# A change to a kernel

A Trainium2 kernel in raw Bass. Each change is traced through the code before it is run; then its result is given, and at the end why.

## The inputs

From the reference program:

~~~python
kernel_name = 'mk_hybrid_d1_jaxref_r8_c53c1b'
~~~

The reference program's inputs, by name, type and shape:

~~~text
L0_attn_a_input_tensor: float32 [8, 256, 128]
L0_attn_a_qkv_weight: float32 [384, 128]
L0_attn_a_qkv_bias: float32 [384]
L0_attn_a_out_weight: float32 [128, 128]
L0_attn_a_out_bias: float32 [128]
L0_attn_b_Wkqv: float32 [16, 128, 264]
L0_attn_b_bkqv: float32 [16, 264]
L0_attn_b_Wp: float32 [128, 128]
L0_attn_b_bp: float32 [128]
L0_ffn_router_w: float32 [8, 128]
L0_ffn_router_b: float32 [8]
L0_ffn_gate_w: float32 [8, 512, 128]
L0_ffn_up_w: float32 [8, 512, 128]
L0_ffn_down_w: float32 [8, 128, 512]
~~~

## The kernel

This version passes the check below. Parts that the changes do not touch are left out, as marked.

~~~python
from contextlib import ExitStack
import concourse.bass as bass
from concourse import mybir
ALU = mybir.AluOpType
ACT = mybir.ActivationFunctionType
AX_X = mybir.AxisListType.X
F32 = mybir.dt.float32
F32R = mybir.dt.float32r
BF16 = mybir.dt.bfloat16
I32 = mybir.dt.int32
U32 = mybir.dt.uint32
P = 128
BATCH, SEQ, D = 8, 256, 128
TILES = BATCH * SEQ // P
CH = SEQ // P
HEADS, DH = 16, 8
GROUPS = 4
QUAD = 32
VCOLS = 16
EXPERTS, TOPK, FF = 8, 2, 512
FCH = FF // P
SLOT_TILES = TILES * TOPK + EXPERTS
LN_EPS = 1e-5
MASKED = -1.0e30
# ... lines 25 to 31 left out
def behind(eng, sem, value):
    if isinstance(value, int) and value <= 0:
        return
    eng.wait_ge(sem, value)
def layer_norm_stats(nc, sem, x_res, mean_var, stats, rstd, work):
    moments, std_in, std_out, rstd_done = sem("moments"), sem("std_in"), sem("std_out"), sem("rstd_done")
    stats_done = sem("stats_done")
    with nc.Block() as block:
        @block.vector
# ... lines 41 to 47 stand in the diff
                dve.bn_aggr(mean_var[:, t, :], stats[:, t, :]).then_inc(moments, 1)
            dve.wait_ge(moments, TILES)
            dve.tensor_scalar(rstd, mean_var[:, :, 1], LN_EPS, None, ALU.add).then_inc(std_in, 1)
            dve.wait_ge(std_out, 1)
            dve.reciprocal(rstd, rstd).then_inc(rstd_done, 1)
            if "vector" in work:
                work["vector"](dve)
        @block.scalar
        def _(act):
            if "scalar_first" in work:
                work["scalar_first"](act)
            act.wait_ge(std_in, 1)
            act.activation(rstd, rstd, ACT.Sqrt).then_inc(std_out, 1)
            if "scalar" in work:
                work["scalar"](act)
# ... lines 63 to 69 stand in the diff
        tag = "c" if causal else "a"
        def sb(name, shape, dt):
            return ctx.enter_context(nc.sbuf_tensor(f"{tag}_{name}", shape, dt))
        def sem(name):
            return kept.enter_context(nc.semaphore(f"{tag}_{name}"))
# ... lines 75 to 87 stand in the diff
                sp.dma_start(dst[:, :], weights[name]).then_inc(loaded, 16)
        if causal:
            with (nc.sbuf_tensor("c_wqT", [P, HEADS, P], F32) as wqT, nc.sbuf_tensor("c_wkT", [P, HEADS, P], F32) as wkT,
                  nc.sbuf_tensor("c_bq", [P, HEADS], F32) as bq, nc.sbuf_tensor("c_bk", [P, HEADS], F32) as bk,
                  nc.sbuf_tensor("c_bqk", [P, HEADS], F32) as bqk,
                  nc.psum_tensor("c_ps_m", [P, HEADS * P], F32) as ps_m, nc.psum_tensor("c_ps_c", [P, 512], F32) as ps_c):
                bqk_made, w_made = sem("bqk_made"), sem("w_made")
                def load_all(sp):
                    load(sp)
                    for dst, name in ((wqT[:, :, :], "wqT"), (wkT[:, :, :], "wkT"), (bq[:, :], "bq"), (bk[:, :], "bk")):
                        sp.dma_start(dst, weights[name]).then_inc(loaded, 16)
                def products(pe):
# ... lines 100 to 106 left out
                    pe.matmul(ps_c[:, 2 * HEADS:3 * HEADS], cst("ones"), bqk[:, :], start=True, stop=True).then_inc(w_made, 1)
                def bias_products(dve):
                    dve.wait_ge(loaded, 8 * 16)
                    dve.tensor_tensor(bqk[:, :], bq[:, :], bk[:, :], ALU.mult).then_inc(bqk_made, 1)
# ... lines 111 to 123 stand in the diff
                    "sync": load_all, "tensor": products, "vector_first": bias_products, "vector": lo_parts,
                    "scalar": hi_parts})
        else:
            with nc.sbuf_tensor("a_wqk", [P, WCOLS], F32) as wqk:
                def load_all(sp):
# ... lines 129 to 142 stand in the diff
        xn = sb("xn", [P, CH, P], F32)
        x_hi = [sb(f"x_hi{p}", [P, SEQ], F32R) for p in TWO]
        x_lo = [sb(f"x_lo{p}", [P, SEQ], F32R) for p in TWO]
        v_st = [sb(f"v_st{p}", [P, CH, HEADS, VCOLS], F32) for p in TWO]
        row_max = [sb(f"row_max{p}", [P, HEADS, CH], F32) for p in TWO]
        shift = [sb(f"shift{p}", [P, HEADS, CH], F32) for p in TWO]
# ... lines 149 to 152 left out
        ST_COLS = SEQ + P if causal else 2 * SEQ
        probs = sb("probs", [P, 8, ST_COLS], F32)
        if causal:
            t_hi = [sb(f"t_hi{p}", [P, HEADS, SEQ], F32R) for p in TWO]
            t_lo = [sb(f"t_lo{p}", [P, HEADS, SEQ], F32R) for p in TWO]
            neg_max = sb("neg_max", [HEADS, SEQ], F32R)
            u_row = [sb(f"u_row{p}", [P, CH, HEADS], F32) for p in TWO]
            pick = sb("pick", [HEADS, HEADS], F32R)
# ... lines 161 to 163 left out
            k_all = sb("k_all", [P, GROUPS, SEQ], F32)
            k_st = [sb(f"k_st{p}", [P, HEADS, SEQ], F32R) for p in TWO]
        def bank(name, n=1):
            return ctx.enter_context(nc.psum_tensor(f"{tag}_{name}", [P, 512 * n], F32))
        ps_s = [bank(f"ps_s{i}") for i in TWO]
        ps_st = [bank(f"ps_st{i}") for i in TWO]
        ps_o = bank("ps_o")
        ps_x = bank("ps_x")
        ps_p = [bank(f"ps_p{i}") for i in TWO]
        consts_set = sem("consts_set")
        xn_ready, xt_done, xhi_ready, xlo_ready = sem("xn_ready"), sem("xt_done"), sem("xhi_ready"), sem("xlo_ready")
        v_done, v_ready, bias_added = sem("v_done"), sem("v_ready"), sem("bias_added")
        proj_done, proj_hi, proj_lo = sem("proj_done"), sem("proj_hi"), sem("proj_lo")
        s_done, max_done, shift_ready, shift_t_done, shift_set = (
            sem("s_done"), sem("max_done"), sem("shift_ready"), sem("shift_t_done"), sem("shift_set"))
        st_done, exp_done, o_done, o_kept = sem("st_done"), sem("exp_done"), sem("o_done"), sem("o_kept")
        ot_done, rinv_done, att_done, att_t_done, att_t_kept, out_done, res_done = (
            sem("ot_done"), sem("rinv_done"), sem("att_done"), sem("att_t_done"), sem("att_t_kept"),
            sem("out_done"), sem("res_done"))
# ... lines 183 to 222 stand in the diff
                step(2 * pair + 2, 0, True, True, True)
                step(2 * pair + 3, 1, True, True, True)
            step(BATCH, 0, False, True, True)
# ... lines 226 to 232 stand in the diff
                for p in TWO:
                    pool.memset(v_st[p][:, :, :, DH:DH + 1], 1.0).then_inc(consts_set, 1)
                    pool.memset(v_st[p][:, :, :, DH + 1:VCOLS], 0.0).then_inc(consts_set, 1)
                def norm(b, p):
                    pool.wait_ge(xn_ready, b + 1)
                    for c in range(CH):
# ... lines 239 to 272 stand in the diff
                            h = 2 * u + r
                            dst, n, col = t_hi[p][:, h, :], P, h
                        elif u < 2:
                            dst, n, col = k_all[0:3 * QUAD, 2 * u + r, :].bitcast(F32R), 3 * QUAD, GROUPS + 2 * u + r
                        else:
                            dst, n, col = q_st[p][0:3 * QUAD, 2 * (u - 2) + r, :], 3 * QUAD, 2 * (u - 2) + r
                        last = act.activation(dst, src[0:n, :], ACT.Identity, bias=bias[0:n, col:col + 1])
                    last.then_inc(proj_hi, 1)
                def shifted(b, p, h):
# ... lines 282 to 289 stand in the diff
                def end(b, p, c, part, _):
# ... lines 291 to 298 stand in the diff
                if causal:
                    dve.tensor_copy(pick[:, :], ident[0:HEADS, 0:HEADS]).then_inc(consts_set, 1)
                else:
                    for p in TWO:
                        dve.memset(q_st[p][3 * QUAD:P, :, :].bitcast(F32), 0.0).then_inc(consts_set, 1)
                        dve.tensor_copy(k_st[p][3 * QUAD:P, :, :],
                                        cst("head")[3 * QUAD:P, :].unsqueeze(2).to_broadcast([QUAD, HEADS, SEQ])
                                        ).then_inc(consts_set, 1)
                def norm(b, p):
# ... lines 308 to 330 stand in the diff
                    dve.wait_ge(proj_hi, b * UNITS + u + 1)
                    for r in range(2):
                        src = ps_p[u % 2][:, r * SEQ:(r + 1) * SEQ]
                        if causal:
                            h = 2 * u + r
                            hi, lo, a, z, col = t_hi[p][:, h, :], t_lo[p][:, h, :], 0, P, h
                        elif u < 2:
                            a, z, col = 2 * QUAD, 3 * QUAD, GROUPS + 2 * u + r
                            hi = k_all[a:z, 2 * u + r, :].bitcast(F32R)
                            lo = hi
                        else:
                            a, z, col = QUAD, 2 * QUAD, 2 * (u - 2) + r
                            hi = q_st[p][a:z, 2 * (u - 2) + r, :]
                            lo = hi
# ... lines 345 to 357 stand in the diff
                        dve.tensor_reduce(row_max[p][:, h, 0:1], ps_s[h % 2][:, 0:P], AX_X, ALU.max)
                        dve.tensor_reduce(row_max[p][:, h, 1:2], ps_s[h % 2][:, P:P + SEQ], AX_X,
                                          ALU.max).then_inc(max_done, 1)
# ... lines 361 to 367 stand in the diff
                        dve.tensor_tensor(m_row[:, :, :], row_max[p][:, :, :], u, ALU.add).then_inc(m_done, 1)
                        dve.wait_ge(m_done, b + 1)
                        dve.tensor_tensor(shift[p][:, :, :], u, m_row[:, :, :], ALU.subtract).then_inc(shift_ready, 1)
                    else:
                        dve.tensor_scalar(shift[p][:, :, :], row_max[p][:, :, :], -1.0, None,
                                          ALU.mult).then_inc(shift_ready, 1)
# ... lines 374 to 383 stand in the diff
                    if part == 0:
                        dve.wait_ge(ot_done, n + 1)
                        o = ps_x[:, :].rearrange("p (h r) -> p h r", r=QUAD)
                        dve.reciprocal(r_inv[:, :], o[:, :, DH]).then_inc(rinv_done, 1)
                        dve.wait_ge(rinv_done, n + 1)
                        dve.tensor_tensor(att[:, :, :], o[:, :, 0:DH],
                                          r_inv[:, :].unsqueeze(2).to_broadcast([P, HEADS, DH]), ALU.mult
                                          ).then_inc(att_done, 1)
                    if part == 2:
# ... lines 393 to 400 stand in the diff
                def three(out, hi_l, lo_l, hi_r, lo_r, first=True, last=True):
                    pe.matmul(out, hi_l, hi_r, start=first, stop=False)
                    pe.matmul(out, hi_l, lo_r, start=False, stop=False)
# ... lines 404 to 422 stand in the diff
                    for r in range(2):
                        if causal:
                            cols, n = slice((2 * u + r) * P, (2 * u + r + 1) * P), P
                        else:
                            g = (GROUPS + 2 * u + r) if u < 2 else 2 * (u - 2) + r
                            cols, n = slice(g * 3 * QUAD, (g + 1) * 3 * QUAD), 3 * QUAD
# ... lines 429 to 431 left out
                def scores(b, p, h):
                    behind(pe, max_done, HEADS * b + h - 1)
                    out = ps_s[h % 2]
                    if causal:
                        pe.wait_ge(proj_lo, b * UNITS + h // 2 + 1)
                        pe.matmul(out[:, 0:P], t_hi[p][:, h, 0:P], x_hi[p][:, 0:P], start=True, stop=False)
                        pe.matmul(out[:, 0:P], ident_bf, causal_bf, start=False, stop=True)
                        pe.matmul(out[:, P:P + SEQ], t_hi[p][:, h, P:SEQ], x_hi[p][:, :], start=True, stop=False)
# ... lines 440 to 475 stand in the diff
                                             q_st[p][:, h // 4, :], start=True, stop=True)
                    last.then_inc(st_done, 1)
                def values(b, p, g):
                    n = GROUPS * b + g
                    pe.wait_ge(probs_ready, 4 * (n + 1))
                    pe.wait_ge(v_ready, b + 1)
# ... lines 482 to 492 left out
                def end(b, p, c, part, i):
                    n = CH * b + c
                    if part == 0:
                        pe.wait_ge(o_kept, GROUPS * (b + 1))
                        if c == 1:
                            pe.wait_ge(res_done, n)
# ... lines 499 to 505 stand in the diff
                        last.then_inc(ot_done, 1)
                    elif part == 1:
                        pe.wait_ge(att_done, n + 1)
                        pe.transpose(ps_x[:, 0:P], att[:, :, :].rearrange("p h d -> p (h d)"), ident).then_inc(att_t_done, 1)
# ... lines 510 to 517 stand in the diff
        def sb(name, shape, dt):
            return ctx.enter_context(nc.sbuf_tensor(f"m{layer}_{name}", shape, dt))
        def sem(name):
            return kept.enter_context(nc.semaphore(f"m{layer}_{name}"))
        layer_norm_stats(nc, sem, x_res, mean_var, stats, rstd[:, :], {})
# ... lines 523 to 526 left out
        with ExitStack() as rctx:
            def rb(name, shape, dt):
                return rctx.enter_context(nc.sbuf_tensor(f"m{layer}_{name}", shape, dt))
            xn = rb("xn", [P, TILES, P], F32)
# ... lines 531 to 618 left out
                def _(act):
                    for q in range(TILES // TPB):
                        act.wait_ge(xt_done, q + 1)
                        act.copy(xt[:, q * TPB:(q + 1) * TPB, :], ps_t[q][:, :].rearrange("p (t k) -> p t k", k=P)
                                 ).then_inc(xt_kept, 1)
                    act.wait_ge(gap_ready, 1)
                    act.activation(ex[:, :], drop[:, :], ACT.Exp).then_inc(ex_done, 1)
# ... lines 626 to 649 left out
                def _(pool):
                    if slots_zeroed is not None:
                        pool.wait_ge(slots_zeroed, 16)
                    pool.wait_ge(slots_ready, 1)
                    for t in range(TILES):
                        for k in range(TOPK):
                            pool.indirect_dma_start(
                                out=slots_dram[:, :], out_offset=bass.IndirectOffsetOnAxis(ap=slot_u[:, k, t:t + 1], axis=0),
                                in_=xn[:, t, :], in_offset=None).then_inc(sent, 16)
                    pool.wait_ge(sent, 16 * TILES * TOPK)
        with ExitStack() as ectx:
            def eb(name, shape, dt):
                return ectx.enter_context(nc.sbuf_tensor(f"m{layer}_{name}", shape, dt))
            TWO = range(2)
# ... lines 664 to 670 left out
            ps = [ectx.enter_context(nc.psum_tensor(f"m{layer}_ps{i}", [P, 512], F32)) for i in range(8)]
# ... lines 672 to 680 left out
                def _(sp):
                    def load(pair):
                        for p in TWO:
                            t = 2 * pair + p
                            behind(sp, t_done, t - 1)
                            sp.dma_start(xs[p][:, :], slots_dram[bass.ds(t * P, P), :]).then_inc(in_landed[p], 16)
                    load(0)
                    with sp.Fori(1, SLOT_TILES // 2) as pair:
                        load(pair)
# ... lines 690 to 729 left out
                def _(act):
                    def front(t, p):
                        act.wait_ge(t_done, t + 1)
                        behind(act, gu_done, t - 1)
                        act.copy(xs_hi[p][:, :], ps_x[:, 0:P]).then_inc(hi_ready, 1)
                    def middle(t, p):
                        act.wait_ge(gu_done, t + 1)
                        act.activation(act_g[p][:, :], ps_g[p][:, :], ACT.Silu).then_inc(silu_done, 1)
                    def back(t, p):
                        act.wait_ge(ht_done, t + 1)
                        act.copy(hid_t[p][:, :, :], ps_h[p][:, :].rearrange("p (f k) -> p f k", k=P)).then_inc(ht_kept, 1)
                    front(0, 0)
                    front(1, 1)
                    middle(0, 0)
                    back(0, 0)
                    with act.Fori(1, SLOT_TILES // 2) as pair:
                        for p in TWO:
                            t = 2 * pair + p
                            front(t, p)
                            middle(t - 1, 1 - p)
                            back(t - 1, 1 - p)
                    middle(SLOT_TILES - 1, 1)
                    back(SLOT_TILES - 1, 1)
# ... lines 753 to 781 left out
                def _(pool):
                    with pool.Fori(0, SLOT_TILES // 2) as pair:
                        for p in TWO:
                            t = 2 * pair + p
                            pool.wait_ge(y_kept, t + 1)
                            pool.dma_start(y_dram[bass.ds(t * P, P), :], ys[p][:, :]).then_inc(out_landed[p], 16)
                    for p in TWO:
                        pool.wait_ge(out_landed[p], 16 * (SLOT_TILES // 2))
        with ExitStack() as cctx:
# ... lines 791 to 793 left out
            with nc.Block() as block:
                @block.gpsimd
                def _(pool):
                    for t in range(TILES):
                        for k in range(TOPK):
                            pool.indirect_dma_start(
                                out=y[:, k, t, :], out_offset=None, in_=y_dram[:, :],
                                in_offset=bass.IndirectOffsetOnAxis(ap=slot_u[:, k, t:t + 1], axis=0)).then_inc(got[t // 4], 16)
                @block.vector
                def _(dve):
                    for t in range(TILES):
                        if t % 4 == 0:
                            dve.wait_ge(got[t // 4], 16 * TOPK * 4)
                        dve.scalar_tensor_tensor(out=x_res[:, t, :], in0=y[:, 0, t, :], scalar=gates[:, 0, t:t + 1],
                                                 in1=x_res[:, t, :], op0=ALU.mult, op1=ALU.add).then_inc(first_added, 1)
                    for t in range(TILES):
                        dve.wait_ge(first_added, t + 1)
                        dve.scalar_tensor_tensor(out=x_res[:, t, :], in0=y[:, 1, t, :], scalar=gates[:, 1, t:t + 1],
                                                 in1=x_res[:, t, :], op0=ALU.mult, op1=ALU.add).then_inc(second_added, 1)
def hybrid_kernel(nc, ins, out):
    with ExitStack() as ctx:
        def sb(name, shape, dt):
            return ctx.enter_context(nc.sbuf_tensor(name, shape, dt))
        def sem(name):
            return ctx.enter_context(nc.semaphore(name))
        x_res = sb("x_res", [P, TILES, P], F32)
        consts = sb("consts", [P, CONST_COLS], F32)
        mean_var = sb("mean_var", [P, TILES, 2], F32)
        stats = sb("stats", [P, TILES, 6], F32)
        rstd = sb("rstd", [P, TILES], F32)
        ones_bf, below_bf, ident_bf, causal_bf = (sb(n, [P, P], BF16) for n in ("ones_bf", "below_bf", "ident_bf", "causal_bf"))
        gate_w = [sb(f"gate_{n}", [P, EXPERTS, FF], F32R) for n in ("hi", "lo")]
        up_w = [sb(f"up_{n}", [P, EXPERTS, FF], F32R) for n in ("hi", "lo")]
        down_w = sb("down_w", [P, EXPERTS, FF], F32)
        router_w = sb("router_w", [P, EXPERTS], F32)
        router_b = sb("router_b", [P, EXPERTS], F32)
        slots_dram = nc.dram_tensor("slots_dram", (SLOT_TILES * P, D), F32, kind="Internal").ap()
        y_dram = nc.dram_tensor("y_dram", (SLOT_TILES * P, D), F32, kind="Internal").ap()
        slots_zeroed = sem("slots_zeroed")
# ... lines 833 to 842 stand in the diff
                    sp.dma_start(consts[:, :], ins["consts"]).then_inc(small, 16)
                    sp.dma_start(to_cast[:, :, :], ins["cast"]).then_inc(small, 16)
# ... lines 845 to 879 stand in the diff
        stored = sem("stored")
        with nc.Block() as block:
            @block.sync
            def _(sp):
                sp.dma_start(out.rearrange("(t p) d -> p t d", p=P), x_res[:, :, :]).then_inc(stored, 16)
                sp.wait_ge(stored, 16)
# ... lines 886 to 901 left out
    causal = np.where(i[None, :] <= i[:, None], 0.0, MASKED)
# ... lines 903 to 916 left out
    consts, cast = constants()
# ... lines 918 to 936 left out
    ins = {k: nc.dram_tensor(f"in_{k}", v.shape, mybir.dt.from_np(v.dtype), kind="ExternalInput").ap()
           for k, v in arrays.items()}
# ... lines 939 to 942 left out
~~~

## The check

Each version is built for the chip and then run in the instruction-level simulator with its race detector on. The run must end, and the outputs must be finite and agree with the reference within bounds. A version can fail by a data race, a semaphore race, a deadlock, NaN or inf, wrong values, a read of memory that it has not written, or a refusal by the build. The simulator fills memory that was never written with NaN and refuses most reads of bytes that still belong to an earlier tile.

## Change 1, to the kernel above

~~~diff
--- before.py
+++ after.py
@@ -41,7 +41,7 @@
         def _(dve):
             if "vector_first" in work:
                 work["vector_first"](dve)
-            with dve.Fori(0, TILES) as t:
+            for t in range(TILES):
                 dve.bn_stats(stats[:, t, :], x_res[:, t, :]).then_inc(stats_done, 1)
             dve.wait_ge(stats_done, TILES)
             for t in range(TILES):
@@ -63,7 +63,7 @@
         for name in ("sync", "gpsimd", "tensor"):
             if name in work:
                 {"sync": block.sync, "gpsimd": block.gpsimd, "tensor": block.tensor}[name](work[name])
-def attention(nc, kept, causal, x_res, mean_var, rstd, stats, cst, ident, ident_bf, causal_bf, weights):
+def attention(nc, kept, causal, x_res, mean_var, rstd, stats, cst, ident, ident_bf, causal_bf, weights, split_w=None):
     scale = float((D if causal else DH) ** -0.5)
     UNITS = HEADS // 2 if causal else 4
     with ExitStack() as ctx:
@@ -75,13 +75,13 @@
         WCOLS = HEADS * P if causal else 2 * GROUPS * 3 * QUAD
         w_hi = sb("w_hi", [P, WCOLS], F32R)
         w_lo = sb("w_lo", [P, WCOLS], F32R)
-        wv_hi, wv_lo = sb("wv_hi", [P, P], F32R), sb("wv_lo", [P, P], F32R)
+        V_COLS = P + HEADS if causal else P
+        wv_hi, wv_lo = sb("wv_hi", [P, V_COLS], F32R), sb("wv_lo", [P, V_COLS], F32R)
         wv, wo = sb("wv", [P, P], F32), sb("wo", [P, P], F32)
         bv, bo = sb("bv", [P, P], F32), sb("bo", [P, P], F32)
         bias = sb("bias", [P, HEADS], F32)
         if causal:
             u_bias = sb("u_bias", [P, HEADS], F32)
-            wu_hi, wu_lo = sb("wu_hi", [P, HEADS], F32R), sb("wu_lo", [P, HEADS], F32R)
         loaded, hi_made = sem("loaded"), sem("hi_made")
         def load(sp):
             for dst, name in ((wv, "wv"), (wo, "wo"), (bv, "bv"), (bo, "bo")):
@@ -111,13 +111,13 @@
                 def hi_parts(act):
                     act.wait_ge(w_made, 1)
                     act.copy(w_hi[:, :], ps_m[:, :])
-                    act.copy(wu_hi[:, :], ps_c[:, HEADS:2 * HEADS])
-                    act.copy(wv_hi[:, :], wv[:, :]).then_inc(hi_made, 1)
+                    act.copy(wv_hi[:, P:V_COLS], ps_c[:, HEADS:2 * HEADS])
+                    act.copy(wv_hi[:, 0:P], wv[:, :]).then_inc(hi_made, 1)
                 def lo_parts(dve):
                     dve.wait_ge(hi_made, 1)
                     dve.tensor_tensor(w_lo[:, :], ps_m[:, :], w_hi[:, :].bitcast(F32), ALU.subtract)
-                    dve.tensor_tensor(wu_lo[:, :], ps_c[:, HEADS:2 * HEADS], wu_hi[:, :].bitcast(F32), ALU.subtract)
-                    dve.tensor_tensor(wv_lo[:, :], wv[:, :], wv_hi[:, :].bitcast(F32), ALU.subtract)
+                    dve.tensor_tensor(wv_lo[:, P:V_COLS], ps_c[:, HEADS:2 * HEADS], wv_hi[:, P:V_COLS].bitcast(F32), ALU.subtract)
+                    dve.tensor_tensor(wv_lo[:, 0:P], wv[:, :], wv_hi[:, 0:P].bitcast(F32), ALU.subtract)
                     dve.tensor_copy(bias[:, :], ps_c[:, 0:HEADS])
                     dve.tensor_copy(u_bias[:, :], ps_c[:, 2 * HEADS:3 * HEADS])
                 layer_norm_stats(nc, sem, x_res, mean_var, stats, rstd[:, :], {
@@ -129,14 +129,18 @@
                     load(sp)
                     sp.dma_start(wqk[:, :], weights["wqk"]).then_inc(loaded, 16)
                     sp.dma_start(bias[:, 0:2 * GROUPS], weights["bqk"]).then_inc(loaded, 16)
+                    gate_w, up_w, big, (gate_in, up_in, down_in), down_w = split_w
+                    for w, w_in in ((gate_w, gate_in), (up_w, up_in)):
+                        sp.dma_start(w[1][:, :, :].rearrange("p e f -> p (e f)").bitcast(F32), w_in).then_inc(big, 16)
+                    sp.dma_start(down_w[:, :, :], down_in).then_inc(big, 16)
                 def hi_parts(act):
                     act.wait_ge(loaded, 6 * 16)
                     act.copy(w_hi[:, :], wqk[:, :])
-                    act.copy(wv_hi[:, :], wv[:, :]).then_inc(hi_made, 1)
+                    act.copy(wv_hi[:, 0:P], wv[:, :]).then_inc(hi_made, 1)
                 def lo_parts(dve):
                     dve.wait_ge(hi_made, 1)
                     dve.tensor_tensor(w_lo[:, :], wqk[:, :], w_hi[:, :].bitcast(F32), ALU.subtract)
-                    dve.tensor_tensor(wv_lo[:, :], wv[:, :], wv_hi[:, :].bitcast(F32), ALU.subtract)
+                    dve.tensor_tensor(wv_lo[:, 0:P], wv[:, :], wv_hi[:, 0:P].bitcast(F32), ALU.subtract)
                 layer_norm_stats(nc, sem, x_res, mean_var, stats, rstd[:, :], {
                     "sync": load_all, "vector": lo_parts, "scalar": hi_parts})
         TWO = range(2)
@@ -183,40 +187,37 @@
         if causal:
             m_done, cut_begun, cut_done = sem("m_done"), sem("cut_begun"), sem("cut_done")
         else:
-            k_even, k_odd = sem("k_even"), sem("k_odd")
+            k_spread, split_hi, split_lo = sem("k_spread"), sem("split_hi"), sem("split_lo")
         probs_ready = cut_done if causal else exp_done
         N_CONST = 6 if causal else 9
-        SLOTS = 20
-        S_LAG = 4
-        V_SLOT = 1
-        TAIL = {3: (0, 0), 5: (0, 1), 7: (0, 2), 9: (1, 0), 11: (1, 1), 13: (1, 2)}
-        AV_LAG = 5
-        def units_at(s):
-            per = UNITS // 4
-            return range(s * per, (s + 1) * per) if 0 <= s < 4 else range(0)
-        def pipeline(eng, pieces, Fori):
+        SLOTS = 22
+        UNIT_SLOT, SPREAD_SLOT, ST_SLOT, S_SLOT, AV_SLOT = 2, 3, 3, 6, 8
+        END_SLOTS = {7: (0, 0), 9: (0, 1), 11: (0, 2), 13: (1, 0), 15: (1, 1), 17: (1, 2)}
+        SPLIT_SLOTS = {10: 0, 16: 1}
+        def pipeline(pieces, Fori):
             def step(i, parity, head, middle, tail):
                 for s in range(SLOTS):
-                    if middle and s < HEADS:
-                        pieces["shifted"](i - 1, 1 - parity, s)
-                    if head:
-                        if s == 0:
-                            pieces["norm"](i, parity)
-                        if s == V_SLOT:
-                            pieces["v"](i, parity)
-                        for u in units_at(s - V_SLOT):
-                            pieces["project"](i, parity, u)
-                        if not causal and 0 <= s - 2 < 4:
-                            for h in range(4 * (s - 2), 4 * (s - 2) + 4):
-                                pieces["spread_k"](i, parity, h)
-                        if 0 <= s - S_LAG < HEADS:
-                            pieces["scores"](i, parity, s - S_LAG)
-                    if middle and s >= AV_LAG and (s - AV_LAG) % 4 == 0 and (s - AV_LAG) // 4 < GROUPS:
-                        pieces["values"](i - 1, 1 - parity, (s - AV_LAG) // 4)
-                    if tail and s in TAIL:
-                        pieces["end"](i - 2, parity, *TAIL[s], i if head else None)
-                if head:
-                    pieces["shift"](i, parity, tail)
+                    if head and s == 0:
+                        pieces["norm"](i, parity)
+                    if middle and s == 1:
+                        pieces["shift"](i - 1, 1 - parity)
+                    if head and s == 1:
+                        pieces["v"](i, parity)
+                    if head and 0 <= s - UNIT_SLOT < UNITS:
+                        pieces["project"](i, parity, s - UNIT_SLOT)
+                    if middle and 0 <= s - ST_SLOT < HEADS:
+                        pieces["shifted"](i - 1, 1 - parity, s - ST_SLOT)
+                    if head and not causal and 0 <= s - SPREAD_SLOT < HEADS // 2:
+                        for h in range(2 * (s - SPREAD_SLOT), 2 * (s - SPREAD_SLOT) + 2):
+                            pieces["spread_k"](i, parity, h)
+                    if head and 0 <= s - S_SLOT < HEADS:
+                        pieces["scores"](i, parity, s - S_SLOT)
+                    if middle and s >= AV_SLOT and (s - AV_SLOT) % 4 == 0 and (s - AV_SLOT) // 4 < GROUPS:
+                        pieces["values"](i - 1, 1 - parity, (s - AV_SLOT) // 4)
+                    if tail and s in END_SLOTS:
+                        pieces["end"](i - 2, parity, *END_SLOTS[s], i if head else None)
+                    if head and not causal and s in SPLIT_SLOTS:
+                        pieces["split"](i, SPLIT_SLOTS[s])
             step(0, 0, True, False, False)
             step(1, 1, True, True, False)
             with Fori(0, BATCH // 2 - 1) as pair:
@@ -226,7 +227,6 @@
             step(BATCH + 1, 1, False, False, True)
         def nothing(*_):
             pass
-        pieces_of = {}
         with nc.Block() as block:
             @block.gpsimd
             def _(pool):
@@ -239,34 +239,36 @@
                         pool.tensor_tensor(x_res[:, b * CH + c, :], x_res[:, b * CH + c, :], bo[:, :],
                                            ALU.add).then_inc(bias_added, 1)
                 def spread_k(b, p, h):
-                    if h % 2 == 0:
-                        return
+                    behind(pool, st_done, HEADS * (b - 1))
                     pool.wait_ge(proj_lo, b * UNITS + h // 8 + 1)
-                    behind(pool, st_done, HEADS * (b - 1))
                     mask = cst("group")[0:3 * QUAD, h % 4:h % 4 + 1].to_broadcast([3 * QUAD, SEQ])
                     pool.tensor_tensor(k_st[p][0:3 * QUAD, h, :], k_all[0:3 * QUAD, h // 4, :], mask, ALU.mult
-                                       ).then_inc(k_odd, 1)
+                                       ).then_inc(k_spread, 1)
+                def split(i, n):
+                    pool.wait_ge(split_hi, 2 * i + n + 1)
+                    hi, lo = split_w[n]
+                    pool.tensor_tensor(lo[:, i, :], lo[:, i, :].bitcast(F32), hi[:, i, :].bitcast(F32),
+                                       ALU.subtract).then_inc(split_lo, 1)
                 def shifted(b, p, h):
                     if causal:
                         pool.wait_ge(exp_done, HEADS * b + h + 1)
                         pool.sem_inc(cut_begun, 1)
-                        slot = 4 * ((h // 4) % 2) + h % 4
-                        diag = probs[:, slot, :].rearrange("p (a q) -> p a q", q=P)[:, 0:3:2, :]
+                        slot, at = (h - h % 2) % 8, (0, SEQ)[h % 2]
+                        diag = probs[:, slot:slot + 2, at:at + P]
                         pool.affine_select(out=diag, in_=diag, compare_op=ALU.is_ge, fill=0.0, base=0,
                                            pattern=[[0, 2], [1, P]], channel_multiplier=-1).then_inc(cut_done, 1)
-                pipeline(pool, dict(norm=norm, v=nothing, project=nothing, spread_k=spread_k, scores=nothing,
-                                    shifted=shifted, values=nothing, end=nothing, shift=nothing), pool.Fori)
+                pipeline(dict(norm=norm, v=nothing, project=nothing, spread_k=spread_k, scores=nothing, split=split,
+                              shifted=shifted, values=nothing, end=nothing, shift=nothing), pool.Fori)
             @block.scalar
             def _(act):
                 def norm(b, p):
                     act.wait_ge(xt_done, b + 1)
                     behind(act, st_done, HEADS * (b - 1))
-                    act.copy(x_hi[p][:, :], ps_x[:, 0:SEQ]).then_inc(xhi_ready, 1)
+                    act.copy(x_hi[p][:, :], ps_p[1][:, 0:SEQ]).then_inc(xhi_ready, 1)
                 def project(b, p, u):
                     act.wait_ge(proj_done, b * UNITS + u + 1)
                     if not causal and u < 2:
-                        behind(act, k_even, HEADS // 2 * b)
-                        behind(act, k_odd, HEADS // 2 * b)
+                        behind(act, k_spread, HEADS * b)
                     for r in range(2):
                         src = ps_p[u % 2][:, r * SEQ:(r + 1) * SEQ]
                         if causal:
@@ -282,8 +284,25 @@
                     n = HEADS * b + h
                     act.wait_ge(st_done, n + 1)
                     behind(act, o_done, GROUPS * b + h // 4 - 1)
-                    slot = 4 * ((h // 4) % 2) + h % 4
-                    act.activation(probs[:, slot, :], ps_st[h % 2][:, 0:ST_COLS], ACT.Exp, scale=scale).then_inc(exp_done, 1)
+                    if causal:
+                        slot, width = (h - h % 2) % 8, (SEQ, P)[h % 2]
+                        at = (0, SEQ)[h % 2]
+                        act.activation(probs[:, slot:slot + 2, at:at + width],
+                                       ps_st[h % 2][:, 0:2 * width].rearrange("p (n q) -> p n q", q=width),
+                                       ACT.Exp, scale=scale).then_inc(exp_done, 1)
+                    else:
+                        act.activation(probs[:, h % 8, :], ps_st[h % 2][:, 0:ST_COLS], ACT.Exp, scale=scale
+                                       ).then_inc(exp_done, 1)
+                def shift_(b, p):
+                    if not causal:
+                        act.wait_ge(shift_t_done, b + 1)
+                        for g in range(2, GROUPS):
+                            last = act.copy(q_st[p][3 * QUAD:3 * QUAD + HEADS, g, :], ps_o[0:HEADS, 0:SEQ])
+                        last.then_inc(shift_set, 1)
+                def split(i, n):
+                    hi, lo = split_w[n]
+                    act.wait_ge(split_w[2], 3 * 16)
+                    act.copy(hi[:, i, :], lo[:, i, :].bitcast(F32)).then_inc(split_hi, 1)
                 def values(b, p, g):
                     act.wait_ge(o_done, GROUPS * b + g + 1)
                     act.copy(o_all[p][:, g, :], ps_o[:, 0:SEQ]).then_inc(o_kept, 1)
@@ -291,8 +310,8 @@
                     if part == 1:
                         act.wait_ge(att_t_done, CH * b + c + 1)
                         act.copy(att_t[:, :], ps_x[:, 0:P]).then_inc(att_t_kept, 1)
-                pipeline(act, dict(norm=norm, v=nothing, project=project, spread_k=nothing, scores=nothing,
-                                   shifted=shifted, values=values, end=end, shift=nothing), act.Fori)
+                pipeline(dict(norm=norm, v=nothing, project=project, spread_k=nothing, scores=nothing, split=split,
+                              shifted=shifted, values=values, end=end, shift=shift_), act.Fori)
             @block.vector
             def _(dve):
                 dve.memset(ps_o[:, :], 0.0).then_inc(consts_set, 1)
@@ -308,23 +327,22 @@
                     behind(dve, xt_done, b)
                     for c in range(CH):
                         t = b * CH + c
-                        one = t if isinstance(t, int) else bass.ds(t, 1)
                         mean = mean_var[:, t:t + 1, 0] if isinstance(t, int) else mean_var[:, bass.ds(t, 1), 0]
                         scl = rstd[:, t:t + 1] if isinstance(t, int) else rstd[:, bass.ds(t, 1)]
                         last = dve.tensor_scalar(xn[:, c, :], x_res[:, t, :], mean, scl, ALU.subtract, ALU.mult)
                     last.then_inc(xn_ready, 1)
                     dve.wait_ge(xhi_ready, b + 1)
-                    dve.tensor_tensor(x_lo[p][:, :], ps_x[:, 0:SEQ], x_hi[p][:, :].bitcast(F32),
+                    dve.tensor_tensor(x_lo[p][:, :], ps_p[1][:, 0:SEQ], x_hi[p][:, :].bitcast(F32),
                                       ALU.subtract).then_inc(xlo_ready, 1)
                 def v(b, p):
                     dve.wait_ge(v_done, b + 1)
                     for c in range(CH):
                         last = dve.tensor_tensor(v_st[p][:, c, :, 0:DH],
-                                                 ps_x[:, c * P:(c + 1) * P].rearrange("p (h d) -> p h d", d=DH),
+                                                 ps_x[:, c * V_COLS:c * V_COLS + P].rearrange("p (h d) -> p h d", d=DH),
                                                  bv[:, :].rearrange("p (h d) -> p h d", d=DH), ALU.add)
                     if causal:
                         for c in range(CH):
-                            at = CH * P + c * HEADS
+                            at = c * V_COLS + P
                             last = dve.tensor_tensor(u_row[p][:, c, :], ps_x[:, at:at + HEADS], u_bias[:, :], ALU.add)
                     last.then_inc(v_ready, 1)
                 def project(b, p, u):
@@ -345,13 +363,6 @@
                         last = dve.scalar_tensor_tensor(out=lo, in0=src[a:z, :], scalar=bias[a:z, col:col + 1],
                                                         in1=hi.bitcast(F32), op0=ALU.add, op1=ALU.subtract)
                     last.then_inc(proj_lo, 1)
-                def spread_k(b, p, h):
-                    if h % 2:
-                        return
-                    dve.wait_ge(proj_lo, b * UNITS + h // 8 + 1)
-                    behind(dve, st_done, HEADS * (b - 1))
-                    dve.tensor_scalar(k_st[p][0:3 * QUAD, h, :], k_all[0:3 * QUAD, h // 4, :],
-                                      cst("group")[0:3 * QUAD, h % 4:h % 4 + 1], None, ALU.mult).then_inc(k_even, 1)
                 def scores(b, p, h):
                     dve.wait_ge(s_done, HEADS * b + h + 1)
                     if causal:
@@ -361,7 +372,7 @@
                     else:
                         dve.tensor_reduce(row_max[p][:, h, :], ps_s[h % 2][:, :].rearrange("p (c k) -> p c k", k=SEQ),
                                           AX_X, ALU.max).then_inc(max_done, 1)
-                def shift_(b, p, _):
+                def shift_(b, p):
                     dve.wait_ge(max_done, HEADS * (b + 1))
                     if causal:
                         u = u_row[p][:, :, :].rearrange("p c h -> p h c")
@@ -374,10 +385,10 @@
                     dve.wait_ge(shift_t_done, b + 1)
                     if causal:
                         behind(dve, st_done, HEADS * b)
-                        dve.tensor_copy(neg_max[:, :], ps_x[0:HEADS, 0:SEQ]).then_inc(shift_set, 1)
+                        dve.tensor_copy(neg_max[:, :], ps_o[0:HEADS, 0:SEQ]).then_inc(shift_set, 1)
                     else:
-                        for g in range(GROUPS):
-                            last = dve.tensor_copy(q_st[p][3 * QUAD:3 * QUAD + HEADS, g, :], ps_x[0:HEADS, 0:SEQ])
+                        for g in range(2):
+                            last = dve.tensor_copy(q_st[p][3 * QUAD:3 * QUAD + HEADS, g, :], ps_o[0:HEADS, 0:SEQ])
                         last.then_inc(shift_set, 1)
                 def end(b, p, c, part, _):
                     n = CH * b + c
@@ -393,8 +404,8 @@
                         dve.wait_ge(out_done, n + 1)
                         dve.wait_ge(bias_added, n + 1)
                         dve.tensor_tensor(x_res[:, n, :], ps_x[:, 0:P], x_res[:, n, :], ALU.add).then_inc(res_done, 1)
-                pipeline(dve, dict(norm=norm, v=v, project=project, spread_k=spread_k, scores=scores,
-                                   shifted=nothing, values=nothing, end=end, shift=shift_), dve.Fori)
+                pipeline(dict(norm=norm, v=v, project=project, spread_k=nothing, scores=scores, split=nothing,
+                              shifted=nothing, values=nothing, end=end, shift=shift_), dve.Fori)
             @block.tensor
             def _(pe):
                 pe.wait_ge(consts_set, N_CONST)
@@ -404,19 +415,16 @@
                     return pe.matmul(out, lo_l, hi_r, start=False, stop=last)
                 def norm(b, p):
                     pe.wait_ge(xn_ready, b + 1)
-                    behind(pe, shift_set, b)
+                    behind(pe, proj_lo, UNITS * b)
                     for c in range(CH):
-                        last = pe.transpose(ps_x[:, c * P:(c + 1) * P], xn[:, c, :], ident)
+                        last = pe.transpose(ps_p[1][:, c * P:(c + 1) * P], xn[:, c, :], ident)
                     last.then_inc(xt_done, 1)
                 def v(b, p):
                     pe.wait_ge(xlo_ready, b + 1)
                     for c in range(CH):
                         cols = slice(c * P, (c + 1) * P)
-                        last = three(ps_x[:, cols], x_hi[p][:, cols], x_lo[p][:, cols], wv_hi[:, :], wv_lo[:, :])
-                    if causal:
-                        for c in range(CH):
-                            cols, at = slice(c * P, (c + 1) * P), CH * P + c * HEADS
-                            last = three(ps_x[:, at:at + HEADS], x_hi[p][:, cols], x_lo[p][:, cols], wu_hi[:, :], wu_lo[:, :])
+                        last = three(ps_x[:, c * V_COLS:(c + 1) * V_COLS], x_hi[p][:, cols], x_lo[p][:, cols],
+                                     wv_hi[:, :], wv_lo[:, :])
                     last.then_inc(v_done, 1)
                 def project(b, p, u):
                     behind(pe, proj_lo, b * UNITS + u - 1)
@@ -440,36 +448,35 @@
                         last = pe.matmul(out[:, SEQ:SEQ + P], ident_bf, causal_bf, start=False, stop=True)
                     else:
                         pe.wait_ge(proj_lo, b * UNITS + 2 + h // 8 + 1)
-                        pe.wait_ge(k_even, HEADS // 2 * b + h // 2 + 1)
-                        pe.wait_ge(k_odd, HEADS // 2 * b + (h + 1) // 2 if h else HEADS // 2 * b) if not (
-                            isinstance(b, int) and b == 0 and h == 0) else None
+                        pe.wait_ge(k_spread, HEADS * b + h + 1)
                         for c in range(CH):
                             last = pe.matmul(out[:, c * SEQ:(c + 1) * SEQ],
                                              q_st[p][0:3 * QUAD, h // 4, c * P:(c + 1) * P], k_st[p][0:3 * QUAD, h, :],
                                              start=True, stop=True)
                     last.then_inc(s_done, 1)
-                def shift_(b, p, tailed):
+                def shift_(b, p):
                     pe.wait_ge(shift_ready, b + 1)
-                    if tailed:
-                        pe.wait_ge(res_done, CH * (b - 1))
-                    else:
-                        pe.wait_ge(v_ready, b + 1)
+                    behind(pe, o_kept, GROUPS * b)
                     for c in range(CH):
-                        last = pe.transpose(ps_x[0:HEADS, c * P:(c + 1) * P], shift[p][:, :, c], ident)
+                        last = pe.transpose(ps_o[0:HEADS, c * P:(c + 1) * P], shift[p][:, :, c], ident)
                     last.then_inc(shift_t_done, 1)
                 def shifted(b, p, h):
                     n = HEADS * b + h
                     if h == 0:
-                        pe.wait_ge(shift_set, b + 1)
+                        pe.wait_ge(shift_set, b + 1 if causal else 2 * b + 2)
                     behind(pe, exp_done, n - 1)
                     out = ps_st[h % 2]
                     if causal:
-                        three(out[:, 0:SEQ], x_hi[p][:, 0:P], x_lo[p][:, 0:P], t_hi[p][:, h, :], t_lo[p][:, h, :], last=False)
-                        pe.matmul(out[:, 0:SEQ], pick[:, h:h + 1].to_broadcast([HEADS, P]), neg_max[:, :], start=False, stop=True)
-                        three(out[:, SEQ:SEQ + P], x_hi[p][:, P:SEQ], x_lo[p][:, P:SEQ], t_hi[p][:, h, P:SEQ],
-                              t_lo[p][:, h, P:SEQ], last=False)
-                        last = pe.matmul(out[:, SEQ:SEQ + P], pick[:, h:h + 1].to_broadcast([HEADS, P]), neg_max[:, P:SEQ],
-                                         start=False, stop=True)
+                        keys = slice(P * (h % 2), P * (h % 2) + P)
+                        pair, width = h - h % 2, (SEQ, P)[h % 2]
+                        q = slice(SEQ - width, SEQ)
+                        both = out[:, 0:2 * width].rearrange("p (n q) -> p n q", q=width)
+                        three(both, x_hi[p][:, keys], x_lo[p][:, keys], t_hi[p][:, pair:pair + 2, q],
+                              t_lo[p][:, pair:pair + 2, q], last=False)
+                        for n in range(2):
+                            one = pair + n
+                            last = pe.matmul(both[:, n, :], pick[:, one:one + 1].to_broadcast([HEADS, P]),
+                                             neg_max[:, q], start=False, stop=(n == 1))
                     else:
                         for c in range(CH):
                             last = pe.matmul(out[:, c * SEQ:(c + 1) * SEQ], k_st[p][:, h, c * P:(c + 1) * P],
@@ -499,7 +506,6 @@
                         elif i is not None:
                             pe.wait_ge(v_ready, i + 1)
                         else:
-                            pe.wait_ge(shift_set, BATCH)
                             behind(pe, res_done, n)
                         for g in range(GROUPS):
                             last = pe.transpose(ps_x[:, g * P:(g + 1) * P], o_all[p][:, g, c * P:(c + 1) * P], ident)
@@ -510,8 +516,8 @@
                     else:
                         pe.wait_ge(att_t_kept, n + 1)
                         pe.matmul(ps_x[:, 0:P], att_t[:, :], wo[:, :], start=True, stop=True).then_inc(out_done, 1)
-                pipeline(pe, dict(norm=norm, v=v, project=project, spread_k=nothing, scores=scores,
-                                  shifted=shifted, values=values, end=end, shift=shift_), pe.Fori)
+                pipeline(dict(norm=norm, v=v, project=project, spread_k=nothing, scores=scores, split=nothing,
+                              shifted=shifted, values=values, end=end, shift=shift_), pe.Fori)
 def experts(nc, kept, layer, x_res, mean_var, rstd, stats, cst, ident, ones_bf, below_bf, gate_w, up_w, down_w, router_w,
             router_b, slots_dram, y_dram, slots_zeroed):
     with ExitStack() as ctx:
@@ -833,10 +839,8 @@
         def cst(name):
             return consts[:, CONST[name][0]:CONST[name][1]]
         ident = cst("ident")
-        with (nc.sbuf_tensor("raw_w", [P, 2, EXPERTS * FF], F32) as raw_w, nc.sbuf_tensor("zeros", [P, SLOT_TILES * P], F32) as zeros,
-              nc.sbuf_tensor("to_cast", [P, 2, P], F32) as to_cast):
-            small, big, zeros_set, split_hi, split_lo, cast = (
-                sem("small"), sem("big"), sem("zeros_set"), sem("split_hi"), sem("split_lo"), sem("cast"))
+        small, big, zeros_set, cast = sem("small"), sem("big"), sem("zeros_set"), sem("cast")
+        with (nc.sbuf_tensor("zeros", [P, SLOT_TILES * P], F32) as zeros, nc.sbuf_tensor("to_cast", [P, 2, P], F32) as to_cast):
             with nc.Block() as block:
                 @block.sync
                 def _(sp):
@@ -845,35 +849,23 @@
                     sp.dma_start(x_res[:, :, :], ins["x"].rearrange("(t p) d -> p t d", p=P)).then_inc(small, 16)
                     sp.dma_start(router_w[:, :], ins["router_w"]).then_inc(small, 16)
                     sp.dma_start(router_b[:, :], ins["router_b"]).then_inc(small, 16)
-                    sp.dma_start(raw_w[:, 0, :], ins["gate_w"]).then_inc(big, 16)
-                    sp.dma_start(raw_w[:, 1, :], ins["up_w"]).then_inc(big, 16)
-                    sp.dma_start(down_w[:, :, :], ins["down_w"]).then_inc(big, 16)
                     sp.wait_ge(zeros_set, 1)
                     sp.dma_start(slots_dram.rearrange("(p a) d -> p (a d)", p=P), zeros[:, :]).then_inc(slots_zeroed, 16)
                     sp.wait_ge(small, 5 * 16)
-                    sp.wait_ge(big, 3 * 16)
+                    sp.wait_ge(slots_zeroed, 16)
                 @block.gpsimd
                 def _(pool):
                     pool.memset(zeros[:, :], 0.0).then_inc(zeros_set, 1)
-                @block.scalar
-                def _(act):
-                    act.wait_ge(big, 3 * 16)
-                    for n, w in enumerate((gate_w, up_w)):
-                        act.copy(w[0][:, :, :].rearrange("p e f -> p (e f)"), raw_w[:, n, :]).then_inc(split_hi, 1)
                 @block.vector
                 def _(dve):
                     dve.wait_ge(small, 5 * 16)
                     for dst, src in ((ones_bf, cst("ones")), (ident_bf, ident), (below_bf, to_cast[:, 0, :]), (causal_bf, to_cast[:, 1, :])):
                         dve.tensor_copy(dst[:, :], src).then_inc(cast, 1)
-                    for n, w in enumerate((gate_w, up_w)):
-                        dve.wait_ge(split_hi, n + 1)
-                        dve.tensor_tensor(w[1][:, :, :].rearrange("p e f -> p (e f)"), raw_w[:, n, :],
-                                          w[0][:, :, :].rearrange("p e f -> p (e f)").bitcast(F32),
-                                          ALU.subtract).then_inc(split_lo, 1)
         moe = (x_res, mean_var, rstd, stats, cst, ident, ones_bf[:, :], below_bf[:, :], gate_w, up_w, down_w, router_w,
                router_b, slots_dram, y_dram)
         attn = (x_res, mean_var, rstd, stats, cst, ident, ident_bf[:, :], causal_bf[:, :])
-        attention(nc, ctx, False, *attn, {k[2:]: v for k, v in ins.items() if k.startswith("a_")})
+        attention(nc, ctx, False, *attn, {k[2:]: v for k, v in ins.items() if k.startswith("a_")},
+                  (gate_w, up_w, big, (ins["gate_w"], ins["up_w"], ins["down_w"]), down_w))
         experts(nc, ctx, 0, *moe, slots_zeroed)
         attention(nc, ctx, True, *attn, {k[2:]: v for k, v in ins.items() if k.startswith("c_")})
         experts(nc, ctx, 1, *moe, None)
~~~

### Trace

1. Hunks in order.
- `layer_norm_stats`: `Fori` becomes a Python loop over `stats`, `stats_done`.
- `attention` gains `split_w`; `wv_hi/wv_lo` widen to `V_COLS` (144 causal, 128 otherwise) and absorb `wu_*`.
- Non-causal `load_all` adds three DMAs on `big`, into `gate_w[1]`, `up_w[1]`, `down_w`.
- The `pipeline` has new slots. `shift` of batch i-1 sits at s=1 of step i. `split` is new.
- Pool does all of `spread_k` (`k_spread`), plus `split` and the paired causal cut.
- ACT reads `ps_p[1]` in `norm`, writes paired `probs`, and has new `shift_` and `split`.
- DVE reads `ps_p[1]`, uses the new `u_row` offset, loses `spread_k`, and its `shift_` reads `ps_o`.
- PE transposes x into `ps_p[1]` and shift into `ps_o`; `v` is one matmul group per chunk; `shifted` works on head pairs.
- Prologue: `raw_w` and the split are dropped; a `slots_zeroed` wait is added.

2. Bn_stats loop: 16 increments, and the wait is `TILES` = 16. Each trip touches its own slice, so it closes.

3. Weights. Are `gate_w`/`up_w` complete before the experts read them? DMA fills `lo`; ACT waits `split_w[2], 3 * 16` = 48 and copies `lo` to `hi`. Pool waits `split_hi, 2 * i + n + 1`: for i=0 that is 1 and 2, for i=7 it is 15 and 16. Slot 10 is n=0 and slot 16 is n=1, so counts match. The index i runs 0..7 and EXPERTS is 8, so all experts are split. The subtraction is in place, elementwise, in SBUF, which GpSimd may do. `big` has exactly three DMAs and is waited only at 48. `split_lo` has no waiter, but the work lies in an earlier block than its use.

4. Prologue: the removed `big` wait had a raw buffer behind it, now gone. The `zeros` buffer is now held until `slots_zeroed` reaches 16, so its release is safe. `down_w` is covered by ACT's wait on `big`.

5. `ps_p[1]` in `norm`. Can the transposes hit a bank still being read? PE waits `proj_lo` at `UNITS * b`; the DVE read behind each `proj_lo` itself follows `proj_hi`. ACT then copies after `xt_done`, and DVE reads after `xhi_ready`. PE waits `xlo_ready` in `v` before project u=1 reuses the bank. Closed, with readers serialised.

6. `ps_x`. `v` has lost its wait through `shift_set`. Does it overwrite a residual still being added? PE waits `xlo_ready >= b+1`; DVE issues that subtract after the previous step's `end` part 2, which increments `res_done`, and the Trainium skill says VectorE's queue is strict FIFO. `end` c=0 waits `v_ready, i + 1`, c=1 waits `res_done, n`; in step 8, n=12 equals two tiles for batches 0 to 5. The columns used are 2·144 = 288, under 512. DVE reads u at `c * V_COLS + P`, that is 128 and 272, which matches the matmul layout.

7. Causal pairs. For even h, keys are 0..127, `width` is 256 and `both` fills 512 columns, one bank. For odd h, keys are 128..255, width 128, 256 columns. ACT writes `probs[:, slot:slot + 2, at:at + width]`: h=0 gives slots 0,1 columns 0..255; h=1 gives columns 256..383; h=15 gives slots 6,7. That is the former layout of `h % 8`. The cut takes columns 0..127 for even h and 256..383 for odd, both diagonal blocks. `values` waits four cuts per group, so both pairs are complete. The two `pick` matmuls add onto columns the paired products wrote. The last carries stop.

8. `k_st` and `k_all`. Pool waits `st_done, HEADS * (b - 1)` and `proj_lo` for h//8. ACT waits `k_spread, HEADS * b` before rewriting `k_all`; scores wait `HEADS * b + h + 1`. One engine increments it, so partial counts are unambiguous. Slots: h=0 spreads at s=3, scores h=0 is at s=6.

9. Deadlock. Step i on PE: norm, shift(i-1), v, project 0, project 1, shifted 0. DVE: norm, shift, v, project. ACT: norm, shift, project, shifted. PE's `shift_ready` comes from DVE after all `max_done` of step i-1; `o_kept, GROUPS * b` comes from ACT's s=20 of the earlier step. At ACT h=8 (s=11) `o_done` 4b+1 is needed, and PE gives it at s=8. Pool's `split` waits only on ACT, which waits only on DMA. No cycle appears.

10. `shift_set` now has two incrementers when non-causal. Can `2 * b + 2` be met by the wrong pair? Neither engine can add for b+1 before `shift_t_done` b+2, which PE posts after this wait. Both increments are needed, so the count holds.

11. `ps_o` in `shift`. Against PE the bank is safe: transposes wait `o_kept, GROUPS * b`, and `values` follows `shift_set` through `probs_ready`. Lines 482 to 492 are left out. What about the two readers? DVE runs `dve.wait_ge(shift_t_done, b + 1)` then copies `ps_o[0:HEADS, 0:SEQ]` for `range(2)`. ACT runs `act.wait_ge(shift_t_done, b + 1)` then copies the same `ps_o[0:HEADS, 0:SEQ]` for `range(2, GROUPS)`. Both are released by one increment. No semaphore passes between them; `shift_set` is met only afterwards.

12. Do the destinations differ? Groups 0,1 against 2,3 of `q_st`, so no bytes are written twice. The source is one bank, partitions 0..15, one quadrant, 256 columns per copy, twice each. The Trainium skill's PSUM page says any two different engines on one bank and quadrant collide, ScalarE read with VectorE read included, raising an error and mostly returning wrong data. For b=0 in step 1 DVE has just posted `shift_ready` and waits; ACT has finished `norm` and waits too, so the overlap is nearly certain. It recurs for b=1 through 7. Elsewhere in the printed code ACT and DVE reads of one bank are chained (`xhi_ready`, `proj_hi`, `hi_made`), so here alone the order is missing.

13. Weighing. Layout, counts, weights and slot order all close. The remaining fault is the unordered ACT and DVE access to `ps_o` in the non-causal attention, first met at shift of batch 0. It is two reads, so a detector that looks only at conflicting writes would let it through, and values would then be right in the simulator; that is the main route to a pass. Forecast: a PSUM bank conflict on `ps_o`, reported as a race.

Verdict before the run: it fails with a data race (chance of passing: 45 in 100).

### Result

The version failed with a data race.

~~~text
PsumBankConflict: PSUM bank conflict (core 0): Activation READ(a_ps_o) and the earlier DVE READ(a_ps_o) both use PSUM bank 4, partitions 0-31, and nothing orders them: the earlier instruction is DVE instruction #80 and engine Activation is only synchronized with DVE instructions through #78.
Prior Instruction I-998 : DVE TensorCopy out=[dt.float32r@a_q_st0_set+98560:[[1024, 16], [1, 256]]] in=[dt.float32@a_ps_o_set:[[512, 16], [1, 256]]]  update:S[a_shift_set]++1
Current Instruction I-471 : ACT TensorCopy wait:S[a_shift_t_done]>=1 out=[dt.float32r@a_q_st0_set+98816:[[1024, 16], [1, 256]]] in=[dt.float32@a_ps_o_set:[[512, 16], [1, 256]]] 
~~~

## Trying a fix

Steps 11 and 12 found this fault. The message's DVE TensorCopy, instruction #80, reads `a_ps_o` and posts `a_shift_set`; the ACT TensorCopy waits only for `a_shift_t_done` at 1. Both use bank 4, partitions 0-31, while ACT is synchronized with DVE only through #78.

~~~diff
--- before.py
+++ after.py
@@ -297,4 +297,5 @@
                     if not causal:
                         act.wait_ge(shift_t_done, b + 1)
+                        act.wait_ge(shift_set, 2 * b + 1)
                         for g in range(2, GROUPS):
                             last = act.copy(q_st[p][3 * QUAD:3 * QUAD + HEADS, g, :], ps_o[0:HEADS, 0:SEQ])
~~~

Batch b starts with `shift_set` at 2b, because PE waited for both copies of the previous batch. DVE raises it to 2b + 1 after its last read, then ACT reads and raises it to 2b + 2, as PE requires. DVE needs nothing from ACT between `norm` and its copy, so no cycle forms. A second fault in the causal pair layout or the weight split, which this stop hid, is the main risk. Chance of passing: 77 in 100.

The patched version passed the check.

The run confirms that the added wait clears the conflict and the build; the patched version was not run on a chip. It cures the fault. ACT's kept wait on `shift_t_done` is now redundant but harmless. ACT and DVE still make two copies each, but no longer at the same time.

## Why change 1 failed

The Trainium skill's PSUM page gives the rule: two engines on one bank and 32-partition quadrant must be ordered, reads included. Before the change DVE alone made all four copies, `for g in range(GROUPS)`, from `ps_x`. On a chip, overlapping copies would do harm: the page measured ScalarE-read with VectorE-read raising the error and mostly returning wrong data. That run was not made here.

The trace in hindsight. The failure and its place were forecast rightly. Step 11 decided it, by placing the two identical waits beside the two reads of `ps_o`; step 12 supplied the bank, the quadrant and the read-with-read rule. Step 10's count holds: PE's `2 * b + 2` needs both engines' increments for the batch. Step 13's doubt, whether the checker flags "two reads", was a guess about the checker and is settled by READ against READ. The 45 in 100 for a pass rested mainly on that doubt. Step 7's reading of the `probs` layout by `values` depends on lines 482 to 492, which are left out; the patched version's pass names no second fault there.

To carry over. When two of TensorE, ScalarE and VectorE access one PSUM bank in the same 32-partition quadrant, check that semaphores order one engine's accesses, reads included, after the other's. A shared producer wait and disjoint destinations do not.
